# Reordering of the Vector work at the end of each routing chunk, and a one-group delay of the down-projection stage across PE, Scalar and Vector in the expert loop

A Trainium2 kernel in raw Bass, reviewed for correctness before it was run.

## The reference

~~~python
import numpy as np
import jax
import jax.numpy as jnp
def _softmax(x, axis=-1):
    return jax.nn.softmax(x, axis=axis)
def _gelu(x):
    return jax.nn.gelu(x, approximate=True)
def _silu(x):
    return jax.nn.silu(x)
def _sigmoid(x):
    return jax.nn.sigmoid(x)
def _layernorm(x, axis=-1, eps=1e-05):
    m = jnp.mean(x, axis=axis, keepdims=True)
    v = jnp.var(x, axis=axis, keepdims=True)
    return (x - m) / jnp.sqrt(v + eps)
def _scatter_add(tgt, idx, src, axis=0):
    return tgt.at[idx].add(src)
def _segment_sum(src, seg, n):
    return jax.ops.segment_sum(src, seg, n)
kernel_name = 'mk_macaron_d1_jaxref_r8_f04208'
def setup_inputs(seed: int=0):
    np.random.seed(seed)
    _w = jnp.asarray
    def _L0_attn_setup():
        import jax, jax.numpy as jnp
        import numpy as np
        BLOCK = 32
        NUM_HEADS = 16
        HEAD_DIM = 128
        FP4_GRID = jnp.array([0.0, 0.5, 1.0, 1.5, 2.0, 3.0, 4.0, 6.0], dtype=jnp.float32)
        def quantize_to_mxfp4(w, block_size=BLOCK):
            D, F = w.shape
            blocks = w.reshape(D // block_size, block_size, F)
            amax = jnp.max(jnp.abs(blocks), axis=1)
            e = jnp.floor(jnp.log2(jnp.maximum(amax, 1e-12) / 6.0))
            scale = jnp.exp2(e)
            v = blocks / scale[:, None, :]
            idx = jnp.argmin(jnp.abs(jnp.abs(v)[..., None] - FP4_GRID), axis=-1)
            codes = jnp.sign(v) * FP4_GRID[idx]
            return (codes.reshape(D, F).astype(jnp.float32), scale.astype(jnp.float32))
        def _mxfp4_matmul(x, codes, scales, block_size=BLOCK):
            w = codes * jnp.repeat(scales, block_size, axis=0)
            return x @ w
        key = jax.random.key(seed)
        ks = jax.random.split(key, 9)
        B, S, D = (2, 256, 256)
        feat = NUM_HEADS * HEAD_DIM
        x = jax.random.normal(ks[0], (B, S, D), dtype=jnp.float32)
        def make_w(k, din, dout):
            w = jax.random.normal(k, (din, dout), dtype=jnp.float32) * (1.0 / np.sqrt(din))
            return quantize_to_mxfp4(w, BLOCK)
        wq_codes, wq_scales = make_w(ks[1], D, feat)
        wk_codes, wk_scales = make_w(ks[2], D, feat)
        wv_codes, wv_scales = make_w(ks[3], D, feat)
        wo_codes, wo_scales = make_w(ks[4], feat, D)
        bq = jnp.zeros((feat,), jnp.float32)
        bk = jnp.zeros((feat,), jnp.float32)
        bv = jnp.zeros((feat,), jnp.float32)
        bo = jnp.zeros((D,), jnp.float32)
        return {'x': x, 'wq_codes': wq_codes, 'wq_scales': wq_scales, 'bq': bq, 'wk_codes': wk_codes, 'wk_scales': wk_scales, 'bk': bk, 'wv_codes': wv_codes, 'wv_scales': wv_scales, 'bv': bv, 'wo_codes': wo_codes, 'wo_scales': wo_scales, 'bo': bo}
    _L0_attn_in = _L0_attn_setup()
    def _L0_ffn_setup():
        import jax, jax.numpy as jnp
        import numpy as np
        B, T, D = (1, 256, 256)
        E, K, F = (64, 4, 64)
        S, SF = (2, 64 * 4)
        CAP = 32
        def _moe_forward(x, router_w, router_bias, gate_w, up_w, down_w, sh_gate_w, sh_up_w, sh_down_w):
            b, t, d = x.shape
            flat = x.reshape(b * t, d)
            N = flat.shape[0]
            logits = flat @ router_w.T
            scores = jax.nn.softmax(logits, axis=-1)
            _, topk_idx = jax.lax.top_k(logits + router_bias, K)
            topk_w = jnp.take_along_axis(scores, topk_idx, axis=-1)
            topk_w = topk_w / topk_w.sum(axis=-1, keepdims=True)
            P = N * K
            e_flat = topk_idx.reshape(-1)
            t_flat = jnp.repeat(jnp.arange(N), K)
            w_flat = topk_w.reshape(-1)
            order = jnp.argsort(e_flat)
            e_s, t_s, w_s = (e_flat[order], t_flat[order], w_flat[order])
            counts = jnp.bincount(e_s, length=E)
            starts = jnp.concatenate([jnp.zeros((1,), counts.dtype), jnp.cumsum(counts)[:-1]])
            pos = jnp.arange(P) - starts[e_s]
            slot = jnp.where(pos < CAP, pos, CAP)
            tok_table = jnp.zeros((E, CAP + 1), jnp.int32).at[e_s, slot].set(t_s)[:, :CAP]
            w_table = jnp.zeros((E, CAP + 1), w_s.dtype).at[e_s, slot].set(w_s)[:, :CAP]
            xg = flat[tok_table]
            g = jnp.einsum('ecd,efd->ecf', xg, gate_w)
            u = jnp.einsum('ecd,efd->ecf', xg, up_w)
            y = jnp.einsum('ecf,edf->ecd', jax.nn.silu(g) * u, down_w)
            out = jnp.zeros_like(flat).at[tok_table.reshape(-1)].add((y * w_table[..., None]).reshape(-1, d))
            sg = jnp.einsum('nd,sfd->nsf', flat, sh_gate_w)
            su = jnp.einsum('nd,sfd->nsf', flat, sh_up_w)
            out = out + jnp.einsum('nsf,sdf->nd', jax.nn.silu(sg) * su, sh_down_w)
            return out.reshape(b, t, d)
        key = jax.random.key(seed)
        ks = jax.random.split(key, 9)
        s = 0.02
        return {'x': jax.random.normal(ks[0], (B, T, D), jnp.float32), 'router_w': jax.random.normal(ks[1], (E, D), jnp.float32) * s, 'router_bias': jnp.zeros((E,), jnp.float32), 'gate_w': jax.random.normal(ks[2], (E, F, D), jnp.float32) * s, 'up_w': jax.random.normal(ks[3], (E, F, D), jnp.float32) * s, 'down_w': jax.random.normal(ks[4], (E, D, F), jnp.float32) * s, 'sh_gate_w': jax.random.normal(ks[5], (S, SF, D), jnp.float32) * s, 'sh_up_w': jax.random.normal(ks[6], (S, SF, D), jnp.float32) * s, 'sh_down_w': jax.random.normal(ks[7], (S, D, SF), jnp.float32) * s}
    _L0_ffn_in = _L0_ffn_setup()
    _d = {'L0_attn_x': _L0_attn_in['x'], 'L0_attn_wq_codes': _L0_attn_in['wq_codes'], 'L0_attn_wq_scales': _L0_attn_in['wq_scales'], 'L0_attn_bq': _L0_attn_in['bq'], 'L0_attn_wk_codes': _L0_attn_in['wk_codes'], 'L0_attn_wk_scales': _L0_attn_in['wk_scales'], 'L0_attn_bk': _L0_attn_in['bk'], 'L0_attn_wv_codes': _L0_attn_in['wv_codes'], 'L0_attn_wv_scales': _L0_attn_in['wv_scales'], 'L0_attn_bv': _L0_attn_in['bv'], 'L0_attn_wo_codes': _L0_attn_in['wo_codes'], 'L0_attn_wo_scales': _L0_attn_in['wo_scales'], 'L0_attn_bo': _L0_attn_in['bo'], 'L0_ffn_router_w': _L0_ffn_in['router_w'], 'L0_ffn_router_bias': _L0_ffn_in['router_bias'], 'L0_ffn_gate_w': _L0_ffn_in['gate_w'], 'L0_ffn_up_w': _L0_ffn_in['up_w'], 'L0_ffn_down_w': _L0_ffn_in['down_w'], 'L0_ffn_sh_gate_w': _L0_ffn_in['sh_gate_w'], 'L0_ffn_sh_up_w': _L0_ffn_in['sh_up_w'], 'L0_ffn_sh_down_w': _L0_ffn_in['sh_down_w']}
    _x0 = _d['L0_attn_x']
    _d['L0_attn_x'] = jax.random.normal(jax.random.fold_in(jax.random.key(seed), 1), (4, 512, 256), dtype=_x0.dtype)
    del _x0
    return _d
def reference(L0_attn_x, L0_attn_wq_codes, L0_attn_wq_scales, L0_attn_bq, L0_attn_wk_codes, L0_attn_wk_scales, L0_attn_bk, L0_attn_wv_codes, L0_attn_wv_scales, L0_attn_bv, L0_attn_wo_codes, L0_attn_wo_scales, L0_attn_bo, L0_ffn_router_w, L0_ffn_router_bias, L0_ffn_gate_w, L0_ffn_up_w, L0_ffn_down_w, L0_ffn_sh_gate_w, L0_ffn_sh_up_w, L0_ffn_sh_down_w):
    def _L0_attn_ref(x, wq_codes, wq_scales, bq, wk_codes, wk_scales, bk, wv_codes, wv_scales, bv, wo_codes, wo_scales, bo):
        import jax, jax.numpy as jnp
        import numpy as np
        BLOCK = 32
        NUM_HEADS = 16
        HEAD_DIM = 128
        FP4_GRID = jnp.array([0.0, 0.5, 1.0, 1.5, 2.0, 3.0, 4.0, 6.0], dtype=jnp.float32)
        def quantize_to_mxfp4(w, block_size=BLOCK):
            D, F = w.shape
            blocks = w.reshape(D // block_size, block_size, F)
            amax = jnp.max(jnp.abs(blocks), axis=1)
            e = jnp.floor(jnp.log2(jnp.maximum(amax, 1e-12) / 6.0))
            scale = jnp.exp2(e)
            v = blocks / scale[:, None, :]
            idx = jnp.argmin(jnp.abs(jnp.abs(v)[..., None] - FP4_GRID), axis=-1)
            codes = jnp.sign(v) * FP4_GRID[idx]
            return (codes.reshape(D, F).astype(jnp.float32), scale.astype(jnp.float32))
        def _mxfp4_matmul(x, codes, scales, block_size=BLOCK):
            w = codes * jnp.repeat(scales, block_size, axis=0)
            return x @ w
        B, S, D = x.shape
        q = _mxfp4_matmul(x, wq_codes, wq_scales) + bq
        k = _mxfp4_matmul(x, wk_codes, wk_scales) + bk
        v = _mxfp4_matmul(x, wv_codes, wv_scales) + bv
        q = q.reshape(B, S, NUM_HEADS, HEAD_DIM)
        k = k.reshape(B, S, NUM_HEADS, HEAD_DIM)
        v = v.reshape(B, S, NUM_HEADS, HEAD_DIM)
        scores = jnp.einsum('bqhd,bkhd->bhqk', q, k) / jnp.sqrt(jnp.float32(HEAD_DIM))
        attn = jax.nn.softmax(scores, axis=-1)
        out = jnp.einsum('bhqk,bkhd->bqhd', attn, v).reshape(B, S, NUM_HEADS * HEAD_DIM)
        return _mxfp4_matmul(out, wo_codes, wo_scales) + bo
    def _L0_ffn_ref(x, router_w, router_bias, gate_w, up_w, down_w, sh_gate_w, sh_up_w, sh_down_w):
        import jax, jax.numpy as jnp
        import numpy as np
        B, T, D = (1, 256, 256)
        E, K, F = (64, 4, 64)
        S, SF = (2, 64 * 4)
        CAP = 32
        def _moe_forward(x, router_w, router_bias, gate_w, up_w, down_w, sh_gate_w, sh_up_w, sh_down_w):
            b, t, d = x.shape
            flat = x.reshape(b * t, d)
            N = flat.shape[0]
            logits = flat @ router_w.T
            scores = jax.nn.softmax(logits, axis=-1)
            _, topk_idx = jax.lax.top_k(logits + router_bias, K)
            topk_w = jnp.take_along_axis(scores, topk_idx, axis=-1)
            topk_w = topk_w / topk_w.sum(axis=-1, keepdims=True)
            P = N * K
            e_flat = topk_idx.reshape(-1)
            t_flat = jnp.repeat(jnp.arange(N), K)
            w_flat = topk_w.reshape(-1)
            order = jnp.argsort(e_flat)
            e_s, t_s, w_s = (e_flat[order], t_flat[order], w_flat[order])
            counts = jnp.bincount(e_s, length=E)
            starts = jnp.concatenate([jnp.zeros((1,), counts.dtype), jnp.cumsum(counts)[:-1]])
            pos = jnp.arange(P) - starts[e_s]
            slot = jnp.where(pos < CAP, pos, CAP)
            tok_table = jnp.zeros((E, CAP + 1), jnp.int32).at[e_s, slot].set(t_s)[:, :CAP]
            w_table = jnp.zeros((E, CAP + 1), w_s.dtype).at[e_s, slot].set(w_s)[:, :CAP]
            xg = flat[tok_table]
            g = jnp.einsum('ecd,efd->ecf', xg, gate_w)
            u = jnp.einsum('ecd,efd->ecf', xg, up_w)
            y = jnp.einsum('ecf,edf->ecd', jax.nn.silu(g) * u, down_w)
            out = jnp.zeros_like(flat).at[tok_table.reshape(-1)].add((y * w_table[..., None]).reshape(-1, d))
            sg = jnp.einsum('nd,sfd->nsf', flat, sh_gate_w)
            su = jnp.einsum('nd,sfd->nsf', flat, sh_up_w)
            out = out + jnp.einsum('nsf,sdf->nd', jax.nn.silu(sg) * su, sh_down_w)
            return out.reshape(b, t, d)
        return _moe_forward(x, router_w, router_bias, gate_w, up_w, down_w, sh_gate_w, sh_up_w, sh_down_w)
    x = L0_attn_x
    x = x + 0.5 * _L0_ffn_ref(_layernorm(x, axis=-1), L0_ffn_router_w, L0_ffn_router_bias, L0_ffn_gate_w, L0_ffn_up_w, L0_ffn_down_w, L0_ffn_sh_gate_w, L0_ffn_sh_up_w, L0_ffn_sh_down_w)
    x = x + _L0_attn_ref(_layernorm(x, axis=-1), L0_attn_wq_codes, L0_attn_wq_scales, L0_attn_bq, L0_attn_wk_codes, L0_attn_wk_scales, L0_attn_bk, L0_attn_wv_codes, L0_attn_wv_scales, L0_attn_bv, L0_attn_wo_codes, L0_attn_wo_scales, L0_attn_bo)
    x = x + 0.5 * _L0_ffn_ref(_layernorm(x, axis=-1), L0_ffn_router_w, L0_ffn_router_bias, L0_ffn_gate_w, L0_ffn_up_w, L0_ffn_down_w, L0_ffn_sh_gate_w, L0_ffn_sh_up_w, L0_ffn_sh_down_w)
    return x
_drawn_inputs = setup_inputs
def setup_inputs(seed=0):
    import zlib
    import numpy as np
    out = dict(_drawn_inputs(seed))
    spreads = {'L0_attn_bq': (0.0, 0.8),
     'L0_attn_bk': (0.0, 0.8),
     'L0_attn_bv': (0.0, 0.1),
     'L0_attn_bo': (0.0, 0.1),
     'L0_ffn_router_bias': (0.0, 0.8)}
    factors = {'L0_attn_wq_scales': 4.061,
     'L0_attn_wk_scales': 4.068,
     'L0_attn_wv_scales': 3.759,
     'L0_ffn_router_w': 8.0,
     'L0_ffn_gate_w': 8.0,
     'L0_ffn_up_w': 8.0,
     'L0_ffn_down_w': 8.0}
    for name, (base, spread) in spreads.items():
        noise = np.random.default_rng([zlib.crc32(name.encode()), seed]).standard_normal(out[name].shape)
        drawn = base * np.exp(spread * noise) if base else spread * noise
        out[name] = jnp.asarray(drawn.astype(out[name].dtype))
    for name, factor in factors.items():
        out[name] = (out[name] * factor).astype(out[name].dtype)
    return out
~~~

## The kernel before

This version passed the check below.

Parts that the change does not touch are left out, as marked.

~~~python
from contextlib import ExitStack
import numpy as np
import concourse.bass as bass
from concourse import mybir
F32 = mybir.dt.float32
F32R = mybir.dt.float32r
I32 = mybir.dt.int32
U32 = mybir.dt.uint32
BF16 = mybir.dt.bfloat16
ACT = mybir.ActivationFunctionType
ALU = mybir.AluOpType
X = mybir.AxisListType.X
P = 128
D = 256
DC = D // P
N = 2048
NT = N // P
E = 64
K = 4
F = 64
CAP = 32
SH = 512
SM = SH // P
EPS = 1e-5
CH = 512
NCH = N // CH
EG = 4
NG = E // EG
ROW = D + E
H = 16
B = 4
S = 512
HD = 128
FEAT = H * HD
BLK = 32
SCALE = 1.0 / float(np.sqrt(np.float32(HD)))
ROUTE_STEPS = 3 + 2 + 1 + K + 7
TABLE_STEPS = 2 * (CAP // 8)
def f32(ap):
    return ap.bitcast(F32)
def apart(eng, passed):
    eng.sem_inc(passed, 1)
class Counter:
    def __init__(self, eng, sem, base):
        self.eng, self.sem, self.base, self.n = eng, sem, base, 0
    def then(self, ins, passed=None):
        self.count(ins)
        self.wait(passed)
    def count(self, ins):
        self.n += 1
        ins.then_inc(self.sem, 1)
    def wait(self, passed=None):
        self.eng.wait_ge(self.sem, self.base + self.n)
        if passed is not None:
            apart(self.eng, passed)
class Memory:
    def __init__(self, nc, ctx, tag):
        self.nc, self.ctx, self.tag, self.sems = nc, ctx, tag, []
    def sb(self, name, shape, dt=F32):
        return self.ctx.enter_context(self.nc.sbuf_tensor(f"{self.tag}_{name}", shape, dt))
    def ps(self, name, shape=(P, 512), dt=F32):
        return self.ctx.enter_context(self.nc.psum_tensor(f"{self.tag}_{name}", list(shape), dt))
    def sem(self, name):
        if not self.sems:
            self.ctx.callback(self.clear)
        self.sems.append(self.nc.alloc_semaphore(name=f"{self.tag}_{name}"))
# ... lines 67 to 70 left out
def prepare(nc, m, a):
# ... lines 72 to 82 left out
    with ExitStack() as ctx:
# ... lines 84 to 108 left out
        def _(pool):
# ... lines 110 to 113 left out
            pool.iota(c["iota_e"][:], [[1, E]], base=0, channel_multiplier=0,
                      allow_small_or_imprecise_dtypes=True).then_inc(consts, 1)
            pool.iota(c["iota_t"][:], [[1, N]], base=0, channel_multiplier=0,
                      allow_small_or_imprecise_dtypes=True).then_inc(consts, 1)
            pool.iota(c["down_t"][:], [[-1, N]], base=N, channel_multiplier=0,
                      allow_small_or_imprecise_dtypes=True).then_inc(consts, 1)
        jobs = []
        for raw, dst in ((raw_g, "gw"), (raw_u, "uw")):
# ... lines 122 to 139 left out
        def _(act):
            for n, (src, dst, w) in enumerate(jobs):
                act.wait_ge(turned, n + 1)
                bank = banks[n % 2]
                if dst is not None:
                    act.activation(dst[0], bank[:], ACT.Copy).then_inc(hi_done, 1)
                elif w == E:
                    v = bank[:, 0:DC * E].rearrange("p (k e) -> p k e", k=DC)
                    act.activation(c["rw"][0][:, :, 0:E], v, ACT.Copy).then_inc(hi_done, 1)
                else:
                    act.activation(c["bq"][:], bank[:, 0:H], ACT.Copy)
                    act.activation(c["bk"][:], bank[:, H:2 * H], ACT.Copy)
                    act.activation(c["bv"][:], bank[:, 2 * H:3 * H], ACT.Copy).then_inc(hi_done, 1)
        @block.vector
        def _(dve):
# ... lines 155 to 161 left out
            for n, (src, dst, w) in enumerate(jobs):
                dve.wait_ge(hi_done, n + 1)
                bank = banks[n % 2]
                if dst is not None:
                    dve.tensor_tensor(dst[1], bank[:], f32(dst[0]), ALU.subtract).then_inc(lo_done, 1)
                elif w == E:
                    v = bank[:, 0:DC * E].rearrange("p (k e) -> p k e", k=DC)
                    dve.tensor_tensor(c["rw"][1][:, :, 0:E], v, f32(c["rw"][0][:, :, 0:E]),
                                      ALU.subtract).then_inc(lo_done, 1)
    return c
def norm_sems(m):
# ... lines 173 to 178 left out
def norm_vector(dve, c, b, s, xT, rows):
    with dve.Fori(0, NT) as i:
        dve.bn_stats(b["stats"][:, bass.ds(i, 1), :], c["x"][:, bass.ds(i, 1), :]).then_inc(s["stats"], 1)
    dve.wait_ge(s["stats"], NT)
    st = b["stats"]
# ... lines 184 to 194 left out
    with dve.Fori(0, NT // 4) as k:
# ... lines 196 to 205 left out
        for h in range(2):
# ... lines 207 to 209 left out
            dve.tensor_tensor(lo, b["bank"][h][:, :].rearrange("p (c t) -> p c t", c=DC), f32(hi),
                              ALU.subtract).then_inc(s["lo_done"], 1)
def norm_pool(pool, c, b, s):
    pool.wait_ge(s["var_ready"], 1)
# ... lines 214 to 228 left out
def norm_scalar(act, b, s, xT):
    with act.Fori(0, NT // 4) as k:
        for h in range(2):
            q = 2 * k + h
            act.wait_ge(s["turned"], q + 1)
            act.activation(xT[0][:, :, bass.ds(q * 2 * P, 2 * P)],
                           b["bank"][h][:, :].rearrange("p (c t) -> p c t", c=DC), ACT.Copy).then_inc(s["hi_done"], 1)
def norm_rows(sp, b, s, rows):
    for h in range(2):
# ... lines 238 to 247 left out
def ffn_shared_and_route(nc, c, r, rows, tok_dram, tag):
    with ExitStack() as ctx:
# ... lines 250 to 280 left out
        block = ctx.enter_context(nc.Block())
        def mm3(pe, out, lhs, rhs, first, last):
            pe.matmul(out, lhs[0], rhs[0], start=first, stop=False)
            pe.matmul(out, lhs[0], rhs[1], start=False, stop=False)
            return pe.matmul(out, lhs[1], rhs[0], start=False, stop=last)
        @block.tensor
        def _(pe):
            norm_tensor(pe, c, nb, ns)
            pe.wait_ge(ns["lo_done"], NT // 2)
            def gate_up(ch, mi, xc):
# ... lines 291 to 293 left out
                for bank, w in ((gate, "gw"), (up, "uw")):
                    for d in range(DC):
                        ins = mm3(pe, bank[mi % 2][:], [v[:, d, mi * P:(mi + 1) * P] for v in c[w]], xc[d],
                                  d == 0, d == DC - 1)
                ins.then_inc(q["gu_done"], 1)
            def shared_down(nth):
                pe.wait_ge(q["lo_done"], (SM - 1) * nth)
                pe.wait_ge(q["lo_last"], nth)
                pe.wait_ge(q["x_added"], 2 * nth)
                for t in range(4):
# ... lines 304 to 307 left out
                    if t % 2 == 1:
                        ins.then_inc(q["down_done"], 1)
            def chunk(ch, first=False):
                xc = [[w[:, d, bass.ds(ch * CH, CH)] for w in xT] for d in range(DC)]
                pe.wait_ge(q["keys_done"], ch)
                for d in range(DC):
                    ins = mm3(pe, rt[:], [w[:, d, :] for w in c["rw"]], xc[d], d == 0, d == DC - 1)
# ... lines 315 to 336 left out
            pe.wait_ge(q["tok_in"], 16)
            pe.transpose(rl[:, 0:NG], tok_g[:], c["ident"][0:NG, 0:NG]).then_inc(q["tok_turned"], 1)
        @block.scalar
        def _(act):
            norm_scalar(act, nb, ns, xT)
            def chunk(ch, first=False):
                act.wait_ge(q["lgT_done"], ch + 1)
                act.wait_ge(q["lg_done"], ch)
                act.activation(lgT[:], rt[0:E, :], ACT.Copy).then_inc(q["lgT_sb"], 1)
                for mi in range(SM):
                    n = ch * SM + mi
                    act.wait_ge(q["gu_done"], n + 1)
                    if not first or mi >= 2:
                        act.wait_ge(q["hid_ready"], n - 1)
# ... lines 351 to 355 left out
                    if mi == 0:
                        act.wait_ge(q["down_done"], 2 * ch)
                    act.activation(hT[0][:, mi, :], hid[mi % 2][:], ACT.Copy).then_inc(q["hi_done"], 1)
            chunk(0, True)
            with act.Fori(1, NCH) as ch:
                chunk(ch)
        @block.vector
        def _(dve):
            norm_vector(dve, c, nb, ns, xT, True)
            mx, z, rz, s4, rs = (small[:, n, :] for n in range(5))
            def wide(v):
                return v.unsqueeze(2).broadcast_to([P, K, E])
            def hidden(ch, mi, first):
                n = ch * SM + mi
                dve.wait_ge(q["sil_done"], n + 1)
# ... lines 371 to 374 left out
                elif not first:
                    dve.wait_ge(q["lo_last"], ch)
                dve.tensor_tensor(hid[mi % 2][:], up[mi % 2][:], sil[mi % 2][:], ALU.mult).then_inc(q["hid_ready"], 1)
            def add_shared(ch):
                for o in range(2):
                    dve.wait_ge(q["down_done"], 2 * ch + o + 1)
                    xs = c["x"][:, bass.ds(ch * 4 + 2 * o, 2), :].rearrange("p a b -> p (a b)")
                    dve.scalar_tensor_tensor(out=xs, in0=down[o][:], scalar=0.5, in1=xs, op0=ALU.mult,
                                             op1=ALU.add).then_inc(q["x_added"], 1)
            def best_keys(n):
                return dve.max(first_keys[:, 8 * n:8 * n + 8], keys[:])
            def drop_keys(n):
                return dve.match_replace(keys[:], first_keys[:, 8 * n:8 * n + 8], keys[:], 0.0)
            def chunk(ch, first=False):
# ... lines 389 to 394 left out
                ro.then(dve.tensor_reduce(mx, lg[:], X, ALU.max))
                dve.tensor_tensor(ex[:], lg[:], wide(mx), ALU.subtract).then_inc(q["shifted"], 1)
                hidden(ch, 0, first)
                ro.then(dve.tensor_tensor(lgb[:], lg[:], c["rbias"][:].unsqueeze(1).broadcast_to([P, K, E]), ALU.add), q["passed"])
                for t in range(4):
                    ins = dve.max(best[:, t, :], lgb[:, t, :])
                ro.then(ins, q["passed"])
                for t in range(4):
                    ins = dve.max_index(besti[:, t, :], best[:, t, :], lgb[:, t, :])
                ro.then(ins)
                ro.then(dve.tensor_copy(bestf[:], besti[:]))
                dve.wait_ge(q["maskT_done"], ch)
                for k in range(K):
                    for t in range(4):
                        if k == 0:
                            ins = dve.tensor_scalar(mask[:, t, :], c["iota_e"][:], bestf[:, t, k:k + 1], None, ALU.is_equal)
                        else:
                            ins = dve.scalar_tensor_tensor(out=mask[:, t, :], in0=c["iota_e"][:],
                                                           scalar=bestf[:, t, k:k + 1], in1=mask[:, t, :],
                                                           op0=ALU.is_equal, op1=ALU.add)
                    ro.then(ins)
                dve.sem_inc(q["mask_ready"], 1)
                if not first:
                    add_shared(ch - 1)
                hidden(ch, 1, first)
                dve.wait_ge(q["exp_done"], ch + 1)
                tb = None if first else Counter(dve, q["table"], (ch - 1) * TABLE_STEPS + 1 + TABLE_STEPS // 2)
                ro.count(dve.tensor_reduce(z, ex[:], X, ALU.add))
                if tb:
                    apart(dve, q["passed"])
                    tb.count(best_keys(2))
                ro.wait()
                ro.count(dve.reciprocal(rz, z))
                if tb:
                    tb.wait(q["passed"])
                    tb.count(drop_keys(2))
                ro.wait()
                ro.count(dve.tensor_tensor(score[:], ex[:], wide(rz), ALU.mult))
                if tb:
                    tb.wait(q["passed"])
                    tb.count(best_keys(3))
                ro.wait()
                ro.count(dve.tensor_tensor(score[:], score[:], mask[:], ALU.mult))
                if tb:
                    tb.wait()
                    tb.count(dve.tensor_copy(keys[:, 0:CAP], first_keys[:]))
                ro.wait()
                ro.then(dve.tensor_reduce(s4, score[:], X, ALU.add))
                ro.then(dve.reciprocal(rs, s4))
                dve.wait_ge(q["w_out"], 16 * ch)
                ro.then(dve.tensor_tensor(wrow[:], score[:], wide(rs), ALU.mult))
                if tb:
                    tb.wait()
                dve.sem_inc(q["w_ready"], 1)
                hidden(ch, 2, first)
                dve.wait_ge(q["maskT_done"], ch + 1)
                dve.tensor_tensor(keys[:, CAP:], rt[0:E, :], c["down_t"][:, bass.ds(ch * CH, CH)],
                                  ALU.mult).then_inc(q["keys_done"], 1)
                hidden(ch, 3, first)
                dve.wait_ge(q["hi_done"], SM * ch + SM)
                dve.tensor_tensor(hT[1][:, SM - 1, :], hid[1][:], f32(hT[0][:, SM - 1, :]),
                                  ALU.subtract).then_inc(q["lo_last"], 1)
                dve.wait_ge(q["keys_done"], ch + 1)
                apart(dve, q["passed"])
                tb = Counter(dve, q["table"], 1 + ch * TABLE_STEPS)
                for n in range(2):
                    tb.then(best_keys(n), q["passed"])
                    tb.then(drop_keys(n), q["passed"])
                assert ro.n == ROUTE_STEPS
            dve.memset(keys[:, 0:CAP], 0.0).then_inc(q["table"], 1)
            dve.wait_ge(q["table"], 1)
            dve.sem_inc(q["x_added"], 2)
            chunk(0, True)
            with dve.Fori(1, NCH) as ch:
                chunk(ch)
            tb = Counter(dve, q["table"], (NCH - 1) * TABLE_STEPS + 1 + TABLE_STEPS // 2)
            tb.then(best_keys(2))
            tb.then(drop_keys(2))
            tb.then(best_keys(3))
            dve.tensor_scalar(tok_e[:], first_keys[:], -1.0, float(N), ALU.mult, ALU.add).then_inc(q["tok_ready"], 1)
            add_shared(NCH - 1)
            dve.wait_ge(q["tok_turned"], 1)
            dve.tensor_copy(r["tok"][:], rl[:, 0:NG]).then_inc(q["tok_kept"], 1)
            dve.wait_ge(q["tok_kept"], 1)
            dve.tensor_scalar(r["tok_i"][:], r["tok"][:], float(N - 1), None, ALU.min)
        @block.gpsimd
        def _(pool):
            norm_pool(pool, c, nb, ns)
            with pool.Fori(0, NCH) as ch:
                for mi in range(SM - 1):
                    pool.wait_ge(q["hi_done"], ch * SM + mi + 1)
                    pool.tensor_tensor(hT[1][:, mi, :], hid[mi % 2][:], f32(hT[0][:, mi, :]),
                                       ALU.subtract).then_inc(q["lo_done"], 1)
        @block.sync
        def _(sp):
            norm_rows(sp, nb, ns, rows)
            wview = rows.rearrange("(c t p) r -> c p t r", t=4, p=P)
            with sp.Fori(0, NCH) as ch:
                sp.wait_ge(q["w_ready"], ch + 1)
                sp.dma_start(wview[bass.ds(ch, 1), :, :, D:ROW].rearrange("c p t r -> (c p) t r"),
                             wrow[:]).then_inc(q["w_out"], 16)
            sp.wait_ge(q["w_out"], 16 * NCH)
            sp.wait_ge(q["tok_ready"], 1)
            sp.dma_start(tok_dram, tok_e[:]).then_inc(q["tok_out"], 16)
# ... lines 499 to 501 left out
def ffn_experts(nc, c, r, rows, a, out, tag):
    with ExitStack() as ctx:
# ... lines 504 to 508 left out
        raw_d = [m.sb(f"raw_d{s}", [P, DC, EG, F]) for s in range(2)]
        guT = [m.sb(f"guT{s}", [P, DC, 2 * EG * F]) for s in range(2)]
        dT = [m.sb(f"dT{s}", [P, 2, D]) for s in range(2)]
        xgT = [m.sb(f"xgT{s}", [P, DC, P]) for s in range(2)]
        sil = [m.sb(f"sil{s}", [P, F]) for s in range(2)]
        hid = [m.sb(f"hid{s}", [P, EG * F]) for s in range(2)]
        hT = [m.sb(f"hT{s}", [P, 2, P]) for s in range(2)]
        wtmp = [m.sb(f"wtmp{s}", [P, E]) for s in range(2)]
        ws = [m.sb(f"ws{s}", [P, 1]) for s in range(2)]
# ... lines 518 to 530 left out
        def _(sp):
            def load(g, s):
# ... lines 533 to 537 left out
                for k in range(DC):
                    src = a["down_w"][bass.ds(e0, EG), k * P:(k + 1) * P, :].rearrange("e p f -> p e f")
                    sp.dma_start(raw_d[s][:, k, :, :], src).then_inc(raw_in[s], 16)
            for s in range(2):
                load(s, s)
            with sp.Fori(1, NG // 2) as k:
                for s in range(2):
                    sp.wait_ge(q["turned"], 2 * k + s - 1)
                    load(2 * k + s, s)
            if out is not None:
                with sp.Fori(0, NT) as i:
                    sp.wait_ge(q["x_done"], i + 1)
                    sp.dma_start(out[bass.ds(i, 1), :, :].rearrange("i p d -> (i p) d"),
                                 c["x"][:, bass.ds(i, 1), :].rearrange("p i d -> p (i d)")).then_inc(q["stored"], 16)
                sp.wait_ge(q["stored"], 16 * NT)
        @block.gpsimd
        def _(pool):
            def gather(g, s, first):
                if not first:
                    pool.wait_ge(q["turned"], g - 1)
                    pool.wait_ge(q["w_ready"], g - 1)
                pool.tensor_copy(idx[s][:], r["tok_i"][:, bass.ds(g, 1)]).then_inc(q["idx_ready"], 1)
                pool.wait_ge(q["idx_ready"], g + 1)
                apart(pool, q["passed"])
                pool.indirect_dma_start(out=xg[s][:], out_offset=None, in_=rows,
                                        in_offset=bass.IndirectOffsetOnAxis(ap=idx[s][:, 0:1], axis=0)
                                        ).then_inc(xg_in[s], 16)
            for s in range(2):
                gather(s, s, True)
            with pool.Fori(1, NG // 2) as k:
                for s in range(2):
                    gather(2 * k + s, s, False)
        @block.tensor
        def _(pe):
            def turn(g, s, nth):
                pe.wait_ge(raw_in[s], 64 * nth)
                pe.wait_ge(q["sb_gu0"], g)
                pe.wait_ge(q["sb_gu1"], g)
                for k in range(DC):
                    for w, raw in enumerate((raw_g, raw_u)):
                        for h in range(2):
                            col = w * EG * F + h * P
                            pe.transpose(b_gu[k][:, col:col + P], raw[s][:, h, k * P:(k + 1) * P], c["ident"][:])
                pe.wait_ge(q["sb_d"], g)
                for h in range(2):
                    for k in range(DC):
                        pe.transpose(b_d[:, h * D + k * P:h * D + (k + 1) * P],
                                     raw_d[s][:, k, 2 * h:2 * h + 2, :].rearrange("p e f -> p (e f)"), c["ident"][:])
                pe.wait_ge(xg_in[s], 16 * nth)
                pe.wait_ge(q["sb_x"], g)
                for k in range(DC):
                    ins = pe.transpose(b_x[:, k * P:(k + 1) * P], xg[s][:, k * P:(k + 1) * P], c["ident"][:])
                ins.then_inc(q["turned"], 1)
            def expert(g, s, more):
                pe.wait_ge(q["sb_gu0"], g + 1)
                pe.wait_ge(q["sb_gu1"], g + 1)
                pe.wait_ge(q["sb_x"], g + 1)
                pe.wait_ge(q["hid_ready"], g)
                for k in range(DC):
                    ins = pe.matmul(b_act[:], xgT[s][:, k, :], guT[s][:, k, :], start=(k == 0), stop=(k == DC - 1))
                ins.then_inc(q["gu_done"], 1)
                if more is not None:
                    turn(g + 1, 1 - s, more)
                pe.wait_ge(q["hid_ready"], g + 1)
                pe.wait_ge(q["sb_h"], g)
                for h in range(2):
                    ins = pe.transpose(b_h[:, h * P:(h + 1) * P], hid[s][:, h * P:(h + 1) * P], c["ident"][:])
                ins.then_inc(q["h_turned"], 1)
                pe.wait_ge(q["sb_h"], g + 1)
                pe.wait_ge(q["sb_d"], g + 1)
                pe.wait_ge(q["y_lo"], g)
                for h in range(2):
                    ins = pe.matmul(b_y[:, 0:D], hT[s][:, h, :], dT[s][:, h, :], start=(h == 0), stop=(h == 1))
                ins.then_inc(q["y_done"], 1)
            turn(0, 0, 1)
            expert(0, 0, 1)
            expert(1, 1, 2)
            with pe.Fori(1, NG // 2 - 1) as k:
                expert(2 * k, 0, k + 1)
                expert(2 * k + 1, 1, k + 2)
            expert(NG - 2, 0, NG // 2)
            expert(NG - 1, 1, None)
            pe.wait_ge(q["y_lo"], NG)
            def collect(i, s, first):
                pe.wait_ge(q["hot_ready"], i + 1)
                if not first:
                    pe.wait_ge(q["x_done"], i - 1)
                for g in range(NG):
                    ins = pe.matmul(sums[s][:], hot[s][:, g, :], y[:, g, :, :].rearrange("p a b -> p (a b)"),
                                    start=(g == 0), stop=(g == NG - 1))
                ins.then_inc(q["sum_done"], 1)
            collect(0, 0, True)
            collect(1, 1, True)
            with pe.Fori(1, NT // 2) as k:
                for s in range(2):
                    collect(2 * k + s, s, False)
        @block.scalar
        def _(act):
            def turned(g, s):
                act.wait_ge(q["turned"], g + 1)
                if not isinstance(g, int) or g >= 2:
                    act.wait_ge(q["gu_done"], g - 1)
                act.activation(guT[s][:, 0, :], b_gu[0][:], ACT.Copy).then_inc(q["sb_gu0"], 1)
                act.activation(xgT[s][:], b_x[:, 0:D].rearrange("p (k t) -> p k t", k=DC),
                               ACT.Copy).then_inc(q["sb_x"], 1)
            def expert(g, s, more):
                act.wait_ge(q["gu_done"], g + 1)
                act.wait_ge(q["sb_gu1"], g + 1)
                for e in range(EG):
                    ps = slice(e * CAP, (e + 1) * CAP)
                    ins = act.activation(sil[s][ps, :], b_act[ps, e * F:(e + 1) * F], ACT.Silu)
                ins.then_inc(q["sil_done"], 1)
                if more:
                    turned(g + 1, 1 - s)
                act.wait_ge(q["h_turned"], g + 1)
                act.activation(hT[s][:], b_h[:, 0:2 * P].rearrange("p (h t) -> p h t", h=2),
                               ACT.Copy).then_inc(q["sb_h"], 1)
                act.wait_ge(q["y_done"], g + 1)
                act.wait_ge(q["w_ready"], g + 1)
                act.activation(y[:, bass.ds(g, 1), 0, :], b_y[:, 0:D], ACT.Copy, scale=ws[s][:, 0:1]).then_inc(q["y_hi"], 1)
            turned(0, 0)
            expert(0, 0, True)
            expert(1, 1, True)
            with act.Fori(1, NG // 2 - 1) as k:
                for s in range(2):
                    expert(2 * k + s, s, True)
            expert(NG - 2, 0, True)
            expert(NG - 1, 1, False)
        @block.vector
        def _(dve):
            for s in range(2):
                dve.memset(hid[s][:], 0.0).then_inc(q["zeroed"], 1)
            dve.wait_ge(q["zeroed"], 2)
            def turned(g, s, first):
                dve.wait_ge(q["turned"], g + 1)
                if not first:
                    dve.wait_ge(q["y_done"], g - 1)
                dve.tensor_copy(guT[s][:, 1, :], b_gu[1][:]).then_inc(q["sb_gu1"], 1)
                dve.tensor_copy(dT[s][:].rearrange("p h d -> p (h d)"), b_d[:]).then_inc(q["sb_d"], 1)
                if not first:
                    dve.wait_ge(q["y_hi"], g - 1)
                dve.tensor_tensor(wtmp[s][:], xg[s][:, D:ROW], c["sel"][:, bass.ds(60 - EG * g, E)],
                                  ALU.mult).then_inc(q["w_step"], 1)
                dve.wait_ge(q["w_step"], g + 1)
                dve.tensor_reduce(ws[s][:], wtmp[s][:], X, ALU.add).then_inc(q["w_ready"], 1)
            def expert(g, s, more, first=False):
                dve.wait_ge(q["sil_done"], g + 1)
                if not first:
                    dve.wait_ge(q["h_turned"], g - 1)
                for e in range(EG):
                    ps = slice(e * CAP, (e + 1) * CAP)
                    ins = dve.tensor_tensor(hid[s][ps, e * F:(e + 1) * F],
                                            b_act[ps, EG * F + e * F:EG * F + (e + 1) * F], sil[s][ps, :], ALU.mult)
                ins.then_inc(q["hid_ready"], 1)
                if more:
                    turned(g + 1, 1 - s, isinstance(g, int) and g + 1 < 2)
                dve.wait_ge(q["y_hi"], g + 1)
                dve.wait_ge(q["w_ready"], g + 1)
                dve.scalar_tensor_tensor(out=y[:, bass.ds(g, 1), 1, :], in0=b_y[:, 0:D], scalar=ws[s][:, 0:1],
                                         in1=f32(y[:, bass.ds(g, 1), 0, :]), op0=ALU.mult,
                                         op1=ALU.subtract).then_inc(q["y_lo"], 1)
            turned(0, 0, True)
            expert(0, 0, True, True)
            expert(1, 1, True, True)
            with dve.Fori(1, NG // 2 - 1) as k:
                for s in range(2):
                    expert(2 * k + s, s, True)
            expert(NG - 2, 0, True)
            expert(NG - 1, 1, False)
            def one_hot(i, s):
                dve.tensor_tensor(hot[s][:], c["iota_t"][:, bass.ds(i * P, P)].unsqueeze(1).broadcast_to([P, NG, P]),
                                  r["tok"][:].unsqueeze(2).broadcast_to([P, NG, P]), ALU.is_equal
                                  ).then_inc(q["hot_ready"], 1)
            def add(i, s):
                dve.wait_ge(q["sum_done"], i + 1)
                xs = c["x"][:, bass.ds(i, 1), :].rearrange("p a b -> p (a b)")
                for h in range(2):
                    ins = dve.scalar_tensor_tensor(out=xs, in0=sums[s][:, h * D:(h + 1) * D], scalar=0.5, in1=xs,
                                                   op0=ALU.mult, op1=ALU.add)
                    if h == 0:
                        ins.then_inc(q["x_part"], 1)
                        dve.wait_ge(q["x_part"], i + 1)
                ins.then_inc(q["x_done"], 1)
            one_hot(0, 0)
            one_hot(1, 1)
            with dve.Fori(0, NT // 2 - 1) as k:
                for s in range(2):
                    add(2 * k + s, s)
                    one_hot(2 * k + s + 2, s)
            for s in range(2):
                add(NT - 2 + s, s)
def attention(nc, c, a, tag):
    with ExitStack() as ctx:
        m = Memory(nc, ctx, tag)
        U = H * B
        xT = [m.sb(f"xT{k}", [P, DC, N], F32R) for k in range(2)]
        nb, ns = norm_buffers(m), norm_sems(m)
        raw_c = m.sb("raw_c", [P, 4, D])
        raw_s = m.sb("raw_s", [P, 4, D])
        w = [[m.sb(f"w{k}_{s}", [P, 4, D], F32R) for k in range(2)] for s in range(2)]
        qT = [[m.sb(f"qT{k}_{s}", [P, S], F32R) for k in range(2)] for s in range(2)]
        kT = [[m.sb(f"kT{k}_{s}", [P, S], F32R) for k in range(2)] for s in range(2)]
        vT = m.sb("vT", [P, S])
        v = [[m.sb(f"v{k}_{s}", [P, 4, HD], F32R) for k in range(2)] for s in range(2)]
        pr = [m.sb(f"pr{s}", [P, 4, S]) for s in range(2)]
        prT = [[m.sb(f"prT{k}_{s}", [P, S], F32R) for k in range(2)] for s in range(2)]
# ... lines 744 to 752 left out
        nb["bank"] = b_s
        sems = ("raw_in w_mul w_hi w_ready bo_added s_done nmax_ready exp_done rinv_ready t_done pt_hi pt_lo pv_done "
                "q_done q_hi q_lo k_done k_hi k_lo vT_done vT_sb v_done v_hi v_lo o_done o_hi o_lo out_done x_added passed")
        q = {n: m.sem(n) for n in sems.split()}
        block = ctx.enter_context(nc.Block())
        LOADS = 11
        def late(t, n):
            return not isinstance(t, int) or t >= n
        def schedule(eng, step):
            for u in range(4):
# ... lines 763 to 771 left out
        def _(sp):
            def load(h):
                for n, name in enumerate(("wq", "wk", "wv")):
# ... lines 775 to 777 left out
                    for k in range(DC):
                        rows = a[name + "_scales"][k * (P // BLK):(k + 1) * (P // BLK), bass.ds(h * HD, HD)]
                        sp.dma_start(raw_s[:, n, k * HD:(k + 1) * HD],
                                     rows.unsqueeze(1).broadcast_to([P // BLK, BLK, HD])).then_inc(q["raw_in"], 16)
                sp.dma_start(raw_c[:, 3, :], a["wo_codes"][bass.ds(h * HD, HD), :]).then_inc(q["raw_in"], 16)
                rows = a["wo_scales"][bass.ds(h * (HD // BLK), HD // BLK), :]
                sp.dma_start(raw_s[:, 3, :], rows.unsqueeze(1).broadcast_to([HD // BLK, BLK, D])).then_inc(q["raw_in"], 16)
            load(0)
            with sp.Fori(1, H) as h:
                sp.wait_ge(q["w_ready"], h)
                load(h)
        @block.gpsimd
        def _(pool):
            def weights(h, s):
                pool.wait_ge(q["raw_in"], 16 * LOADS * (h + 1))
                pool.tensor_tensor(raw_c[:], raw_c[:], raw_s[:], ALU.mult).then_inc(q["w_mul"], 1)
                pool.wait_ge(q["w_mul"], h + 1)
                if late(h, 2):
# ... lines 796 to 798 left out
                pool.wait_ge(q["w_hi"], h + 1)
                pool.tensor_tensor(w[s][1][:], raw_c[:], f32(w[s][0][:]), ALU.subtract).then_inc(q["w_ready"], 1)
            norm_pool(pool, c, nb, ns)
            weights(0, 0)
# ... lines 803 to 810 left out
        def _(pe):
            def mm3(out, lhs, rhs, first, last):
                pe.matmul(out, lhs[0], rhs[0], start=first, stop=False)
                pe.matmul(out, lhs[0], rhs[1], start=False, stop=False)
# ... lines 815 to 821 left out
            def queries(u, j, hd):
                if j % 4 == 0:
                    pe.wait_ge(q["w_ready"], hd + 1)
                if late(u, 2):
                    pe.wait_ge(q["vT_sb"], u - 1)
# ... lines 827 to 835 left out
            def values(u, j):
                pe.wait_ge(q["q_lo"], u + 2 if later(u, 1) else U)
                project(b_p[0], 2, j).then_inc(q["vT_done"], 1)
            def turn_values(u):
                pe.wait_ge(q["k_lo"], u + 2 if later(u, 1) else U)
                pe.wait_ge(q["vT_sb"], u + 1)
                for t in range(4):
                    ins = pe.transpose(b_p[1][:, t * P:(t + 1) * P], vT[:, t * P:(t + 1) * P], c["ident"][:])
                ins.then_inc(q["v_done"], 1)
            def scores(u, j, i):
# ... lines 846 to 850 left out
                mm3(b_s[i % 2][:], [t[:, i * P:(i + 1) * P] for t in qT[j % 2]], [t[:] for t in kT[j % 2]],
                    True, True).then_inc(q["s_done"], 1)
            def turn_probs(u, j, kb):
                if kb == 0:
# ... lines 855 to 911 left out
        def _(act):
# ... lines 913 to 929 left out
            def turned_values(u, j):
                act.wait_ge(q["v_done"], u + 1)
                if late(u, 1):
                    act.wait_ge(q["pv_done"], 4 * (u - 1))
                act.activation(v[j % 2][0][:].rearrange("p t d -> p (t d)"), b_p[1][:], ACT.Copy).then_inc(q["v_hi"], 1)
            def exps(u, j, i):
                if i == 0 and late(u, 1):
# ... lines 937 to 941 left out
            def turned_probs(u, kb):
                act.wait_ge(q["t_done"], 4 * u + kb + 1)
                if late(4 * u + kb if isinstance(u, int) else u, 2):
                    act.wait_ge(q["pv_done"], 4 * u + kb - 1)
                act.activation(prT[kb % 2][0][:], b_t[kb % 2][:], ACT.Copy).then_inc(q["pt_hi"], 1)
            def outputs(u, j):
                act.wait_ge(q["pv_done"], 4 * u + 4)
                if late(u, 2):
                    act.wait_ge(q["out_done"], 2 * (u - 1))
                act.activation(oT[j % 2][0][:], b_o[:], ACT.Copy).then_inc(q["o_hi"], 1)
            def step(u, j):
                if late(u, 1):
# ... lines 954 to 977 left out
        def _(dve):
            def low(hi, bank, dst, ready, n, done):
                dve.wait_ge(q[ready], n)
                dve.tensor_tensor(dst, bank, f32(hi), ALU.subtract).then_inc(q[done], 1)
            def low_biased(t, bank, name, b, u, j):
                dve.wait_ge(q[name + "_hi"], u + 1)
# ... lines 984 to 993 left out
            def add(u, j, o):
# ... lines 995 to 1000 left out
                ins.then_inc(q["x_added"], 1)
            def outputs(n, j):
                low(oT[j % 2][0][:], b_o[:], oT[j % 2][1][:], "o_hi", n, "o_lo")
            def step(u, j):
# ... lines 1005 to 1039 left out
def macaron_layer(nc, a, out):
    rows = nc.dram_tensor("rows", (N, ROW), F32).ap()
    tok_dram = nc.dram_tensor("tok_dram", (E, CAP), F32).ap()
# ... lines 1043 to 1051 left out
NAMES = [("x", "L0_attn_x")] + [(f"{w}_{t}", f"L0_attn_{w}_{t}") for w in ("wq", "wk", "wv", "wo") for t in ("codes", "scales")] \
# ... lines 1053 to 1055 left out
def kernel(**inputs):
# ... lines 1057 to 1060 left out
    for short, name in NAMES:
        arr = np.ascontiguousarray(inputs[name])
        arrays[f"in_{short}"] = arr
        args[short] = nc.dram_tensor(f"in_{short}", arr.shape, mybir.dt.from_np(arr.dtype), kind="ExternalInput").ap()
    out = nc.dram_tensor("out", (B, S, D), F32, kind="ExternalOutput").ap()
# ... lines 1066 to 1069 left out
~~~

## The change

The change aims to remove stalls by letting each engine do ready work before waiting on another. In the routing chunk, the key product moves ahead of the last two hidden products, and the first top-8 search is issued before the wait on Scalar for the last low part. In the expert loop, the down projection of group g-1 and its scaling and high/low split are deferred into the trip of group g, behind the transposes for group g+1. The final group is drained by one extra `outputs(NG - 1, 1)` on each of the three engines.

~~~diff
--- before.py
+++ after.py
@@ -445,22 +445,24 @@
                 ro.then(dve.tensor_tensor(wrow[:], score[:], wide(rs), ALU.mult))
                 if tb:
                     tb.wait()
                 dve.sem_inc(q["w_ready"], 1)
-                hidden(ch, 2, first)
                 dve.wait_ge(q["maskT_done"], ch + 1)
                 dve.tensor_tensor(keys[:, CAP:], rt[0:E, :], c["down_t"][:, bass.ds(ch * CH, CH)],
                                   ALU.mult).then_inc(q["keys_done"], 1)
+                hidden(ch, 2, first)
                 hidden(ch, 3, first)
+                dve.wait_ge(q["keys_done"], ch + 1)
+                apart(dve, q["passed"])
+                tb = Counter(dve, q["table"], 1 + ch * TABLE_STEPS)
+                tb.count(best_keys(0))
                 dve.wait_ge(q["hi_done"], SM * ch + SM)
                 dve.tensor_tensor(hT[1][:, SM - 1, :], hid[1][:], f32(hT[0][:, SM - 1, :]),
                                   ALU.subtract).then_inc(q["lo_last"], 1)
-                dve.wait_ge(q["keys_done"], ch + 1)
-                apart(dve, q["passed"])
-                tb = Counter(dve, q["table"], 1 + ch * TABLE_STEPS)
-                for n in range(2):
-                    tb.then(best_keys(n), q["passed"])
-                    tb.then(drop_keys(n), q["passed"])
+                tb.wait(q["passed"])
+                tb.then(drop_keys(0), q["passed"])
+                tb.then(best_keys(1), q["passed"])
+                tb.then(drop_keys(1), q["passed"])
                 assert ro.n == ROUTE_STEPS
             dve.memset(keys[:, 0:CAP], 0.0).then_inc(q["table"], 1)
             dve.wait_ge(q["table"], 1)
             dve.sem_inc(q["x_added"], 2)
@@ -587,9 +589,16 @@
                 pe.wait_ge(q["sb_x"], g)
                 for k in range(DC):
                     ins = pe.transpose(b_x[:, k * P:(k + 1) * P], xg[s][:, k * P:(k + 1) * P], c["ident"][:])
                 ins.then_inc(q["turned"], 1)
-            def expert(g, s, more):
+            def outputs(n, s):
+                pe.wait_ge(q["sb_h"], n + 1)
+                pe.wait_ge(q["sb_d"], n + 1)
+                pe.wait_ge(q["y_lo"], n)
+                for h in range(2):
+                    ins = pe.matmul(b_y[:, 0:D], hT[s][:, h, :], dT[s][:, h, :], start=(h == 0), stop=(h == 1))
+                ins.then_inc(q["y_done"], 1)
+            def expert(g, s, more, first=False):
                 pe.wait_ge(q["sb_gu0"], g + 1)
                 pe.wait_ge(q["sb_gu1"], g + 1)
                 pe.wait_ge(q["sb_x"], g + 1)
                 pe.wait_ge(q["hid_ready"], g)
@@ -597,27 +606,24 @@
                     ins = pe.matmul(b_act[:], xgT[s][:, k, :], guT[s][:, k, :], start=(k == 0), stop=(k == DC - 1))
                 ins.then_inc(q["gu_done"], 1)
                 if more is not None:
                     turn(g + 1, 1 - s, more)
+                if not first:
+                    outputs(g - 1, 1 - s)
                 pe.wait_ge(q["hid_ready"], g + 1)
                 pe.wait_ge(q["sb_h"], g)
                 for h in range(2):
                     ins = pe.transpose(b_h[:, h * P:(h + 1) * P], hid[s][:, h * P:(h + 1) * P], c["ident"][:])
                 ins.then_inc(q["h_turned"], 1)
-                pe.wait_ge(q["sb_h"], g + 1)
-                pe.wait_ge(q["sb_d"], g + 1)
-                pe.wait_ge(q["y_lo"], g)
-                for h in range(2):
-                    ins = pe.matmul(b_y[:, 0:D], hT[s][:, h, :], dT[s][:, h, :], start=(h == 0), stop=(h == 1))
-                ins.then_inc(q["y_done"], 1)
             turn(0, 0, 1)
-            expert(0, 0, 1)
+            expert(0, 0, 1, True)
             expert(1, 1, 2)
             with pe.Fori(1, NG // 2 - 1) as k:
                 expert(2 * k, 0, k + 1)
                 expert(2 * k + 1, 1, k + 2)
             expert(NG - 2, 0, NG // 2)
             expert(NG - 1, 1, None)
+            outputs(NG - 1, 1)
             pe.wait_ge(q["y_lo"], NG)
             def collect(i, s, first):
                 pe.wait_ge(q["hot_ready"], i + 1)
                 if not first:
@@ -639,44 +645,57 @@
                     act.wait_ge(q["gu_done"], g - 1)
                 act.activation(guT[s][:, 0, :], b_gu[0][:], ACT.Copy).then_inc(q["sb_gu0"], 1)
                 act.activation(xgT[s][:], b_x[:, 0:D].rearrange("p (k t) -> p k t", k=DC),
                                ACT.Copy).then_inc(q["sb_x"], 1)
-            def expert(g, s, more):
+            def outputs(n, s):
+                act.wait_ge(q["y_done"], n + 1)
+                act.wait_ge(q["w_ready"], n + 1)
+                act.activation(y[:, bass.ds(n, 1), 0, :], b_y[:, 0:D], ACT.Copy, scale=ws[s][:, 0:1]).then_inc(q["y_hi"], 1)
+            def expert(g, s, more, first=False):
                 act.wait_ge(q["gu_done"], g + 1)
                 act.wait_ge(q["sb_gu1"], g + 1)
                 for e in range(EG):
                     ps = slice(e * CAP, (e + 1) * CAP)
                     ins = act.activation(sil[s][ps, :], b_act[ps, e * F:(e + 1) * F], ACT.Silu)
                 ins.then_inc(q["sil_done"], 1)
                 if more:
                     turned(g + 1, 1 - s)
+                if not first:
+                    outputs(g - 1, 1 - s)
                 act.wait_ge(q["h_turned"], g + 1)
                 act.activation(hT[s][:], b_h[:, 0:2 * P].rearrange("p (h t) -> p h t", h=2),
                                ACT.Copy).then_inc(q["sb_h"], 1)
-                act.wait_ge(q["y_done"], g + 1)
-                act.wait_ge(q["w_ready"], g + 1)
-                act.activation(y[:, bass.ds(g, 1), 0, :], b_y[:, 0:D], ACT.Copy, scale=ws[s][:, 0:1]).then_inc(q["y_hi"], 1)
             turned(0, 0)
-            expert(0, 0, True)
+            expert(0, 0, True, True)
             expert(1, 1, True)
             with act.Fori(1, NG // 2 - 1) as k:
                 for s in range(2):
                     expert(2 * k + s, s, True)
             expert(NG - 2, 0, True)
             expert(NG - 1, 1, False)
+            outputs(NG - 1, 1)
         @block.vector
         def _(dve):
             for s in range(2):
                 dve.memset(hid[s][:], 0.0).then_inc(q["zeroed"], 1)
             dve.wait_ge(q["zeroed"], 2)
+            def outputs(n, s):
+                dve.wait_ge(q["y_hi"], n + 1)
+                dve.wait_ge(q["w_ready"], n + 1)
+                dve.scalar_tensor_tensor(out=y[:, bass.ds(n, 1), 1, :], in0=b_y[:, 0:D], scalar=ws[s][:, 0:1],
+                                         in1=f32(y[:, bass.ds(n, 1), 0, :]), op0=ALU.mult,
+                                         op1=ALU.subtract).then_inc(q["y_lo"], 1)
             def turned(g, s, first):
                 dve.wait_ge(q["turned"], g + 1)
                 if not first:
+                    dve.wait_ge(q["gu_done"], g - 1)
+                dve.tensor_copy(guT[s][:, 1, :], b_gu[1][:]).then_inc(q["sb_gu1"], 1)
+                if not first:
                     dve.wait_ge(q["y_done"], g - 1)
-                dve.tensor_copy(guT[s][:, 1, :], b_gu[1][:]).then_inc(q["sb_gu1"], 1)
                 dve.tensor_copy(dT[s][:].rearrange("p h d -> p (h d)"), b_d[:]).then_inc(q["sb_d"], 1)
                 if not first:
-                    dve.wait_ge(q["y_hi"], g - 1)
+                    outputs(g - 2, s)
+                    dve.wait_ge(q["y_lo"], g - 1)
                 dve.tensor_tensor(wtmp[s][:], xg[s][:, D:ROW], c["sel"][:, bass.ds(60 - EG * g, E)],
                                   ALU.mult).then_inc(q["w_step"], 1)
                 dve.wait_ge(q["w_step"], g + 1)
                 dve.tensor_reduce(ws[s][:], wtmp[s][:], X, ALU.add).then_inc(q["w_ready"], 1)
@@ -690,21 +709,19 @@
                                             b_act[ps, EG * F + e * F:EG * F + (e + 1) * F], sil[s][ps, :], ALU.mult)
                 ins.then_inc(q["hid_ready"], 1)
                 if more:
                     turned(g + 1, 1 - s, isinstance(g, int) and g + 1 < 2)
-                dve.wait_ge(q["y_hi"], g + 1)
-                dve.wait_ge(q["w_ready"], g + 1)
-                dve.scalar_tensor_tensor(out=y[:, bass.ds(g, 1), 1, :], in0=b_y[:, 0:D], scalar=ws[s][:, 0:1],
-                                         in1=f32(y[:, bass.ds(g, 1), 0, :]), op0=ALU.mult,
-                                         op1=ALU.subtract).then_inc(q["y_lo"], 1)
+                else:
+                    outputs(g - 1, 1 - s)
             turned(0, 0, True)
             expert(0, 0, True, True)
             expert(1, 1, True, True)
             with dve.Fori(1, NG // 2 - 1) as k:
                 for s in range(2):
                     expert(2 * k + s, s, True)
             expert(NG - 2, 0, True)
             expert(NG - 1, 1, False)
+            outputs(NG - 1, 1)
             def one_hot(i, s):
                 dve.tensor_tensor(hot[s][:], c["iota_t"][:, bass.ds(i * P, P)].unsqueeze(1).broadcast_to([P, NG, P]),
                                   r["tok"][:].unsqueeze(2).broadcast_to([P, NG, P]), ALU.is_equal
                                   ).then_inc(q["hot_ready"], 1)
~~~

## The check

The check is the build for the chip, then a run in the instruction-level simulator with its race detector on. The run must end, and the outputs must be finite and agree with the reference within bounds. The ways it can end:

A. it passes
B. a data race: two accesses to the same memory (SBUF, PSUM or DRAM) that nothing orders, a PSUM bank conflict among them
C. a semaphore race: a wait that different increments can meet, or an increment or clear that is not ordered with a wait and can change what the wait sees
D. deadlock or hang: instructions wait on each other for ever, whether the build finds the cycle, the simulator stops, or the run times out
E. NaN or inf turns up in an output or on the way
F. wrong values: finite, but they differ from the reference by more than the check allows
G. a read of memory that was never written or still holds another tile's data, or an access out of bounds
H. the build refuses the kernel: no space, an operand or instruction that the hardware rules do not allow, or a check of the builder such as low-precision accumulation
I. the chip stops the program with an error

## The review, before the run

**Deadlock in the skewed expert loop (the main risk).** Trip g on each engine runs as follows:
- PE: the `b_act` matmul, `turn(g+1)`, `outputs(g-1)`, then the `b_h` transposes.
- Scalar: silu(g), `turned(g+1)`, `outputs(g-1)`, then the `hT` copy for g.
- Vector: hid(g), then `turned(g+1)`, which contains `outputs(g-1)`.

PE `outputs(g-1)` needs `sb_h` ≥ g, which comes from the end of Scalar trip g-1. It needs `sb_d` ≥ g, from Vector `turned(g-1)`. It needs `y_lo` ≥ g-1, from Vector `outputs(g-2)` in trip g-1. All three lie in earlier trips.

Vector in trip g waits `y_done` ≥ g for `dT`. PE supplies it after `turn(g+1)`, and neither step needs the new `sb_d`. Vector then waits `y_hi` ≥ g, which Scalar supplies after its own `turned(g+1)`. PE needs `hid_ready` ≥ g+1 only afterwards, and Vector posts that first in its trip. There is no cycle.

The gather for group g waits `w_ready` ≥ g-1, now behind `y_lo` g-3. That is produced in trip g-3, while PE needs the gather in trip g-1.

**Ends of the loop.** Trip 0 skips `outputs` on PE and Scalar through `first`, and Vector's `turned(1)` skips it too. Trip 1 does n=0, the Fori trips do n=1..12, and trip 14 does n=13. Trip 15 does n=14 (Vector through `else`), and the tail does n=15. Each of `y_done`, `y_hi` and `y_lo` therefore reaches 16, which meets `pe.wait_ge(q["y_lo"], NG)`.

**Buffer reuse.**
- `b_y`: PE waits `y_lo` ≥ n. Vector reads after `y_hi`, so both readers have finished and no bank is shared in time. The Trainium skill's PSUM page treats two engines on one bank and quadrant as an error even for read against read.
- `guT[s][:, 1]`: the new `gu_done` ≥ g-1 covers matmul g-2.
- `dT[s]`: `y_done` ≥ g-1 covers the projection of g-2.
- `hT[s]`: written for g after Scalar waited `y_done` ≥ g. The last reader was g-2.
- `ws[s]`: `outputs(g - 2, s)` waits `y_hi`, then `dve.wait_ge(q["y_lo"], g - 1)` covers Vector's own scalar read. The Trainium skill's VectorE page warns that same-engine order alone is not safe when such an operand is read after its write; it does not speak of a rewrite after the read.
- `wtmp[s]`: the `w_ready` ≥ g-1 wait inside `outputs` finishes the old reduce.
- `b_act`, `b_h`, `b_d`, `b_gu` and `b_x`: the guards are unchanged or still reached.
- Bank reuse by `sums`: before `collect`, PE has seen `sb_gu0`, `sb_gu1`, `sb_x`, `sb_d`, `sb_h`, `hid_ready` and `y_lo` at 16.

**Routing chunk.** The `maskT_done` wait now precedes `hidden(ch, 2, first)`. This would hang only if PE's mask transpose needed hidden(2). With two gate/up banks, `gate_up` for mi=3 should need only hidden(1). Scalar's visible wait for mi=3 is `hid_ready` ≥ n-1, which is also hidden(1). `mask_ready`, `add_shared` and hidden(1) are already past. The PE order sits in omitted lines, so this is the place that deserves the least trust.

`keys` is safe. The prior table search and copy were closed by `tb.wait()` before `w_ready`, and `keys_done` is awaited before `best_keys(0)`.

Table counts hold. Four steps from base 1+8·ch are followed by four in the next chunk from 8·(ch-1)+5. `tb.wait` waits base+1 before `drop_keys(0)`. Every max or match_replace in the reordered block still has an `apart` between its wait and itself.

`lo_last` still follows `hi_done` ≥ 4·ch+4.

**Indices and numerics.** `bass.ds(n, 1)` with n=2k+s-1 spans 1..12 in the loop. Arithmetic, dtypes and accumulation flags are unchanged. `hid` is still zeroed before use, and no new uninitialised read appears.

**Build.** The helpers are defined before use and only a few more register expressions arise.

Chances: A 90%, B 3%, C 1%, D 3%, E 0.5%, F 1%, G 0.5%, H 0.7%, I 0.3%.

Forecast: A.

## The result

The version passed the check.

## Which parts matter

Each of these was run through the same check:

- the change without its part at lines 606 to 620 (from `pe.wait_ge(q["sb_h"], g + 1)`) of the kernel before: was refused by the build ("ValueError: I-1352: sem-ge-imm wait on semaphore #113 (e1_y_lo) compares with -1, which the hardware reads as unsigned 4294967295. A wait value must be between 0 and 2147483647. /   line 1089, in kernel: result = run_bass_kernel_spmd(nc, [arrays], core_ids=[0])")
- the change without its part at lines 674 to 707 (from `dve.wait_ge(q["y_done"], g - 1)`) of the kernel before: passed the check

## Why

The version passed. In the expert loop the delay is one trip on PE, Scalar and Vector, and nothing needed for the delayed group comes from a later step that waits on it.

**No cycle.** In trip g, PE runs `turn(g + 1, 1 - s, more)`, then `outputs(g - 1, 1 - s)`, and only then waits `pe.wait_ge(q["hid_ready"], g + 1)`. Inside `outputs`, the waits on `sb_h` and `sb_d` ask for g and the wait on `y_lo` asks for g-1. All three are posted in earlier trips: `hT` by Scalar at the end of trip g-1, `dT` by Vector in trip g-2, and `y_lo` by Vector in trip g-1.

The second partial run supports this with less slack. It kept Vector's old body, so Vector ended trip g waiting for `y_hi` ≥ g+1. Scalar and PE meet that wait only in trip g+1. It still passed, because PE does `outputs(g)` in trip g+1 before it waits for `hid_ready` ≥ g+2. What Vector must supply first, `sb_gu1` and `sb_d` at g+2, `hid_ready` and `w_ready` at g+1 and `y_lo` at g, is already posted.

So Vector's part of the change is not needed to pass this check. It moves Vector's wait later in the schedule.

**The first trip.** `expert(0, 0, 1, True)` keeps PE from calling `outputs(-1, 1)`. The first partial run went back to `expert(0, 0, 1)`, put the old projection back at the end of each PE trip beside the new `outputs` call, and lost PE's final drain. The build refused it: "sem-ge-imm wait on semaphore #113 (e1_y_lo) compares with -1". That is `pe.wait_ge(q["y_lo"], n)` with n = -1. The build stopped there, so nothing after that point in that variant was exercised.

**The last trip.** Trips 1 to 15 do groups 0 to 14, and `outputs(NG - 1, 1)` does group 15 on each engine, so `y_lo` reaches 16. Had only PE's drain been left out, PE would stand at `pe.wait_ge(q["y_lo"], NG)`. Vector would wait for `y_hi` 16 and Scalar for `y_done` 16, which PE would never post: a hang (not run).

**Buffers.**
- `b_y` has one writer and two readers in sequence. PE waits for `y_lo` ≥ n, and Vector reads only after `y_hi`.
- `ws[s]` is rewritten after `outputs(g - 2, s)` and `dve.wait_ge(q["y_lo"], g - 1)`.
- `dT[s]` is rewritten after `y_done` ≥ g-1.
- The argument `1 - s` picks the other slot for group g-1. With `s` instead, PE would multiply the wrong `hT` and `dT` (not run).

The new `dve.wait_ge(q["gu_done"], g - 1)` guards `guT[s][:, 1, :]`. The same order already follows from `sil_done` ≥ g, which Vector awaits before the hidden product of group g-1 and Scalar posts only after `gu_done` ≥ g. Removing that wait alone should therefore not change the order (not run).

**Routing.** The table search counts 1, 2, 3, 4 from `1 + ch * TABLE_STEPS`, as before. `tb.wait(q["passed"])` still closes `best_keys(0)` before `drop_keys(0)`. `keys_done` is awaited before the search reads `keys`.

**Not settled.** No run left out the routing part. That `maskT_done` does not depend on `hidden(ch, 2, first)`, and which PSUM banks `b_y` and `b_h` use, both lie in omitted lines. The passes of the whole version and of the second partial run, which kept the routing part and PE's delay, speak for the first; for separate banks of `b_y` and `b_h` only the pass of the whole version speaks, since Vector's old body reads `b_y` before it posts the `hid_ready` that PE awaits ahead of `b_h`. The waits inside Vector's new `turned` were not removed one at a time while the delay stayed in place.

## On a chip

The pass was in the simulator, and nothing shown ran on a chip. The skew lets PE write `b_h` while Scalar or Vector may still read `b_y`; by the Trainium skill's PSUM page, two engines on one bank and quadrant at once raise an error, so the separation rests on bank assignments in lines left out above. Whether the reordering saves time on a chip is not shown either.

## The review in hindsight

The forecast was right. The deciding step was the trip-by-trip trace of the three engines: "All three lie in earlier trips", followed by the remark that PE needs `hid_ready` ≥ g+1 "only afterwards, and Vector posts that first in its trip". The partial run with Vector's old body fits this trace, since that variant passes only if PE's delayed projection stands ahead of that wait.

The count at the ends was also right. "Trip 0 skips `outputs` on PE and Scalar through `first`" names the very argument whose loss made the build refuse the first partial version. The review noted that the trip is skipped, but did not say that the alternative is a wait value of -1.

One small gap is in "the new `gu_done` ≥ g-1 covers matmul g-2". This is true, but `sil_done` ≥ g, awaited earlier on Vector, already gives that order. The review did not separate waits that carry the order from waits that repeat it. The routing doubt was placed correctly in lines that are not shown.

## What to carry to other kernels

When a pipeline stage is delayed by one trip, trace each engine's trip in program order and check that every wait of the delayed stage is met by an earlier trip or by a step ahead of any wait on that stage. Check the first trip for a group index of -1: here the build refused a semaphore wait that compared with -1. Check that each engine drains the last group, so that the final counts still reach the waits after the loop. A delay on some engines can pass the check without the matching delay on another, as the run with Vector's old body showed.
